# A change to a kernel

A Trainium2 kernel in raw Bass. Each change is traced through the code before it is run; then its result is given, and at the end why.

## The inputs

The reference program's inputs, by name, type and shape:

~~~text
L0_attn_a_x: float32 [4, 1024, 128]
L0_attn_a_Wq: float32 [128, 128]
L0_attn_a_Wk: float32 [128, 128]
L0_attn_a_Wv: float32 [128, 128]
L0_attn_a_Wo: float32 [128, 128]
L0_attn_b_Wq: float32 [128, 128]
L0_attn_b_bq: float32 [128]
L0_attn_b_Wk: float32 [128, 128]
L0_attn_b_bk: float32 [128]
L0_attn_b_Wv: float32 [128, 128]
L0_attn_b_bv: float32 [128]
L0_attn_b_Wa: float32 [16, 128]
L0_attn_b_ba: float32 [16]
L0_attn_b_Wb: float32 [16, 128]
L0_attn_b_bb: float32 [16]
L0_attn_b_conv_q: float32 [128, 1, 4]
L0_attn_b_conv_k: float32 [128, 1, 4]
L0_attn_b_conv_v: float32 [128, 1, 4]
L0_attn_b_Wo: float32 [128, 128]
L0_attn_b_bo: float32 [128]
L0_ffn_gate_w: float32 [128, 8]
L0_ffn_w1: float32 [8, 128, 256]
L0_ffn_w2: float32 [8, 256, 128]
L0_ffn_w3: float32 [8, 128, 256]
~~~

## The kernel

This version passes the check below. Parts that the changes do not touch are left out, as marked.

~~~python
from contextlib import ExitStack
import concourse.bass as bass
from concourse import mybir
F32 = mybir.dt.float32
BF16 = mybir.dt.bfloat16
ALU = mybir.AluOpType
ACT = mybir.ActivationFunctionType
AX = mybir.AxisListType
P = 128
H = 16
D = P // H
B = 4
S = 1024
N = B * S
NT = N // P
TB = S // P
CH = 512
NC_ = N // CH
CT = CH // P
LN_EPS = 1e-5
L2_EPS = 1e-6
NPART = 3
# ... lines 23 to 26 left out
GH = 4
NQ = H // GH
E, F = 8, 256
MF = F // P
VW = D + 1
class Count:
    def __init__(self, eng, sem, start=0):
        self.eng, self.sem, self.n = eng, sem, start
    def done(self, ins):
        ins.then_inc(self.sem, 1)
        self.n = self.n + 1
        self.eng.wait_ge(self.sem, self.n)
def wait_used(eng, sem, value):
    if not (isinstance(value, int) and value <= 0):
        eng.wait_ge(sem, value)
# ... lines 42 to 50 left out
class Mem:
    def __init__(self, nc, ctx, phase):
        self.nc, self.ctx, self.phase, self.used = nc, ctx, phase, []
    def sb(self, name, shape, dt=F32):
        return self.ctx.enter_context(self.nc.sbuf_tensor(f"{self.phase}_{name}", shape, dt))
    def ps(self, name, shape, dt=F32):
        return self.ctx.enter_context(self.nc.psum_tensor(f"{self.phase}_{name}", shape, dt))
    def sem(self, name):
        s = self.ctx.enter_context(self.nc.semaphore(f"{self.phase}_{name}"))
        self.used.append(s)
        return s
    def sems(self, name, n):
        return [self.sem(f"{name}{i}") for i in range(n)]
# ... lines 64 to 78 left out
def load_and_turn_weights(nc, g, ins):
    with ExitStack() as ctx:
# ... lines 81 to 96 left out
        s_chain = m.sem("chain")
# ... lines 98 to 120 left out
        def _(pool):
# ... lines 122 to 127 left out
            pool.affine_select(out=g.ident[:, :], in_=g.ident[:, :], compare_op=ALU.not_equal, fill=1.0,
                               base=0, pattern=[[-1, P]], channel_multiplier=1).then_inc(s_id, 1)
            for d in range(D):
                for i, w in enumerate([D / (D - 1), 1.0 / (D - 1)]):
                    v = g.varsel[:, i, 32 * i:32 * i + H]
                    pool.wait_ge(s_sel, 2 * d + i)
                    pool.affine_select(out=v, in_=v, compare_op=ALU.not_equal, fill=w, base=-H * d,
                                       pattern=[[-1, H]], channel_multiplier=1).then_inc(s_sel, 1)
# ... lines 136 to 160 left out
def bn_stats_of(nc, g, tile):
    if isinstance(tile, int):
        return nc.vector.bn_stats(g.stats[:, tile, :], g.x[:, tile, :])
    one = bass.ds(tile, 1)
    return nc.vector.bn_stats(g.stats[:, one, :].rearrange("p o s -> p (o s)"),
                              g.x[:, one, :].rearrange("p o c -> p (o c)"))
# ... lines 167 to 176 left out
        s_chain = m.sem("chain")
# ... lines 178 to 202 left out
def project_qkv(nc, g, scr):
    with ExitStack() as ctx:
# ... lines 205 to 216 left out
        s_xn = m.sems("xn", 2)
        s_turn = m.sems("turned", 2)
        s_xnT = m.sems("xnT", 2)
        s_proj = [m.sems(f"proj_{w}", 2) for w in "qk"]
        s_v = m.sems("v", 2)
        s_vout = m.sems("v_out", 2)
        s_sq = [m.sems(f"square_{w}", 2) for w in "qk"]
        s_p1 = [m.sems(f"part1_{w}", 2) for w in "qk"]
        s_r = [m.sems(f"rest_{w}", 2) for w in "qk"]
        s_p2 = [m.sems(f"part2_{w}", 2) for w in "qk"]
        s_p3 = [m.sems(f"part3_{w}", 2) for w in "qk"]
        s_var = m.sems("var", 2)
        s_v1 = m.sems("vpart1_", 2)
        s_vr = m.sems("vrest", 2)
        s_v2 = m.sems("vpart2_", 2)
        s_v3 = m.sems("vpart3_", 2)
        s_out = m.sems("stored", 2)
# ... lines 234 to 237 left out
        def _(pool):
            pool.memset(g.v1[:, :, :, D:VW], 1.0).then_inc(s_ones, 1)
            n = 1
            for op in (*g.q_op, *g.k_op):
                pool.wait_ge(s_ones, n)
                pool.memset(op[64:P, :, :].bitcast(mybir.dt.uint32), 0).then_inc(s_ones, 1)
# ... lines 244 to 249 left out
        def _(act):
            def normalise(i, p):
                wait_used(act, s_turn[p], i)
                for t in range(CT):
                    tile = (2 * i + p) * CT + t
                    ins = act.activation(xn[:, p, t, :], g.x[:, bass.ds(tile, 1), :], ACT.Identity,
                                         bias=g.nmr[:, bass.ds(tile, 1)], scale=g.rstd[:, bass.ds(tile, 1)])
                ins.then_inc(s_xn[p], 1)
            normalise(0, 0)
            def body(i, last):
                for p in range(2):
# ... lines 261 to 263 left out
                    for w in range(2):
# ... lines 265 to 267 left out
                        act.activation(parts[w][:, p, 0, :], ps_qk[w][p][:, :], ACT.Copy).then_inc(s_p1[w][p], 1)
                    for w in range(2):
                        act.wait_ge(s_r[w][p], i + 1)
                        act.activation(parts[w][:, p, 1, :], rest[w][:, p, :], ACT.Copy).then_inc(s_p2[w][p], 1)
                    act.wait_ge(s_var[p], i + 1)
                    act.activation(vparts[:, p, 0, :], ps_var[0:48, :], ACT.Copy).then_inc(s_v1[p], 1)
                    act.wait_ge(s_vr[p], i + 1)
                    act.activation(vparts[:, p, 1, :], vrest[:, p, :], ACT.Copy).then_inc(s_v2[p], 1)
            chunk_pairs(act, body)
        @block.tensor
        def _(pe):
            def turn(i, p):
                pe.wait_ge(s_xn[p], i + 1)
# ... lines 281 to 364 left out
def load_terms(sp, g, scr, b, s, i):
    heads, tok, row = slice(s * GH, (s + 1) * GH), slice(b * S, (b + 1) * S), i * NPART * K1
# ... lines 367 to 375 left out
STEPS = GH * TB
STRIP = 32
def attend(nc, g, scr):
    with ExitStack() as ctx:
# ... lines 380 to 466 left out
        def _(pe):
            def scores_for_max(b, s, a, k):
# ... lines 469 to 475 left out
                for c in range(P // STRIP):
                    at = qt * P + c * STRIP
# ... lines 478 to 482 left out
            def scores_for_prob(b, s, j):
                u = NQ * b + s
                half, kt, h = j // STEPS, j % STEPS // GH, j % GH
# ... lines 486 to 489 left out
                for c in range(P // STRIP):
                    at = kt * P + c * STRIP
# ... lines 492 to 494 left out
            def pv(b, s, v, part):
                u = NQ * b + s
                half, kt = v // TB, v % TB
# ... lines 498 to 512 left out
            def combine(b, s, half):
                u = NQ * b + s
                pe.wait_ge(s_acc, 2 * u + half + 1)
# ... lines 516 to 519 left out
            def turn_max(b, s):
# ... lines 521 to 524 left out
                pe.transpose(ps_acc[0][0:STEPS, 0:P], negmax[:, s % 2, :], g.ident[:, :]).then_inc(s_nmT, 1)
# ... lines 526 to 557 left out
        def _(act):
            def copy_acc(b, s, half, part):
                u = NQ * b + s
                if part == 0:
                    act.wait_ge(s_pv, 4 * TB * u + 2 * TB * (half + 1))
                    if not (b == 0 and s == 0):
                        act.wait_ge(s_comb, 2 * u + half - 1)
# ... lines 565 to 568 left out
            def take_max(u):
# ... lines 570 to 572 left out
                act.activation(nm_rows[:, :], ps_acc[0][0:STEPS, 0:P], ACT.Copy).then_inc(s_split, 1)
# ... lines 574 to 592 left out
        def _(dve):
# ... lines 594 to 600 left out
            def normalise(b, s, half):
                u = NQ * b + s
                dve.wait_ge(s_comb, 2 * u + half + 1)
                dve.reciprocal(rsum[:, half, :, :], comb[half][:, :, :, D]).then_inc(s_rsum, 1)
                dve.wait_ge(s_rsum, 2 * u + half + 1)
                tile = b * TB + half * CT
                out = g.o[:, tile:tile + CT, s * GH * D:(s + 1) * GH * D].rearrange("p t (g d) -> p t g d", g=GH)
                dve.tensor_tensor(out, comb[half][:, :, :, 0:D],
                                  rsum[:, half, :, :].unsqueeze(3).to_broadcast([P, CT, GH, D]),
                                  ALU.mult).then_inc(s_norm, 1)
# ... lines 611 to 627 left out
def project_out_a(nc, g, ins):
    with ExitStack() as ctx:
# ... lines 630 to 633 left out
        ps_y = [m.ps(f"ps_y{p}", [P, CH]) for p in range(2)]
# ... lines 635 to 648 left out
        def _(sp):
            for e in range(E):
                sp.dma_start(g.w_all[:, e, 0:F], ins["f_w1"][e]).then_inc(g.s_experts, 16)
                sp.dma_start(g.w_all[:, e, F:2 * F], ins["f_w3"][e]).then_inc(g.s_experts, 16)
                sp.dma_start(g.w_all[:, e, 2 * F:3 * F].rearrange("p (m c) -> p m c", m=MF),
                             ins["f_w2"][e].rearrange("(m p) c -> p m c", p=P)).then_inc(g.s_experts, 16)
        @block.scalar
        def _(act):
            def take_o(c):
                act.wait_ge(s_turn, c + 1)
                wait_used(act, s_y, c - 1)
                act.activation(oT[:, c % 2, :], ps_t[c % 2][:, :], ACT.Copy).then_inc(s_oT, 1)
            def take_x(c):
                act.wait_ge(s_xturn, c + 1)
                wait_used(act, s_log, c - 1)
                act.activation(xT[:, c % 2, :], ps_x[c % 2][:, :], ACT.Copy).then_inc(s_xT, 1)
# ... lines 665 to 713 left out
        def _(dve):
# ... lines 715 to 717 left out
            for c in range(NC_):
                dve.wait_ge(s_y, c + 1)
                xc = g.x[:, c * CT:(c + 1) * CT, :]
                dve.tensor_tensor(xc, xc, ps_y[c % 2][:, :].rearrange("p (t c) -> p t c", t=CT),
                                  ALU.add).then_inc(s_add, 1)
                dve.wait_ge(s_add, c + 1)
                for t in range(CT):
                    bn_stats_of(nc, g, c * CT + t)
            dve.wait_ge(s_log, NC_)
# ... lines 727 to 738 stand in the diff
    _, values = nc.values_load_multi_w_load_instructions(
        where, engines=[engine], min_val=0, max_val=max(NT * ROW, E * WE),
        skip_runtime_bounds_check_because="the plan is made of counts that the shapes bound")
    return values
def bounded(nc, value, low, high):
    return nc.s_assert_within(value, low, high,
                              skip_runtime_bounds_check_because="the plan is made of counts that the shapes bound")
def part_of(tile):
    return max(i for i in range(len(PARTS)) if PARTS[i] <= tile)
def moe(nc, g, ins, scr, phase, layer, norm_next, out=None):
    with ExitStack() as ctx:
        m = Mem(nc, ctx, phase)
        wall = g.w_all[:, :, :].rearrange("p e f -> p (e f)")
        xr = m.sb("xr", [P, NT, ROW])
# ... lines 753 to 758 left out
        earlier = m.sb("earlier", [P, P])
# ... lines 760 to 762 left out
        tile_back = m.sb("tile_back", [P, 1])
        unit = m.sb("unit", [P, NT])
        incid = m.sb("incid", [P, E, PAIRS])
        order = m.sb("order", [P, P])
        exp_f = m.sb("exp_f", [P, E])
        tile_b = m.sb("tile_b", [P, 1], BF16)
        exp_b = m.sb("exp_b", [P, E], BF16)
        left = m.sb("left", [P, NT, E])
        at = m.sb("at", [P, NT, E])
        hot = m.sb("hot", [P, 2, NT, E])
# ... lines 773 to 786 stand in the diff
        weight = m.sb("weight", [P, 2, NT])
        part = m.sb("part", [P, 2, NT, E])
        upper = m.sb("upper", [P, PAIRS])
        lower = m.sb("lower", [P, PAIRS])
        meets = m.sb("meets", [P, PAIRS])
        hits = m.sb("hits", [P, E, PAIRS])
        needed = m.sb("needed", [P, E])
        local = m.sb("local", [P, E])
        prefix = m.sb("prefix", [P, 1])
        upto = m.sb("upto", [P, E])
        turn_of = m.sb("turn_of", [P, E, P], BF16)
        w_f = m.sb("w_f", [1, NPASS])
        c_f = m.sb("c_f", [1, NPASS])
        row_at = m.sb("row_at", [1, NPASS], mybir.dt.int32)
# ... lines 801 to 818 stand in the diff
        s_var = m.sem("var")
        s_std = m.sem("std")
        s_nmr = m.sem("scales")
        s_xn = m.sem("xn")
        s_tables = m.sem("tables")
        s_incid = m.sem("incidence")
        s_earlier = m.sem("earlier")
        s_carry = m.sem("carry")
        s_clear = m.sem("cleared")
        s_chain = m.sem("route_chain")
        s_chosen = m.sem("chosen")
        s_pos = m.sem("positions")
        s_count = m.sem("tile_counts")
        s_prefix = m.sem("tile_prefix")
        s_turns = m.sem("pass_turns")
        s_passes = m.sem("passes")
        s_plan = m.sem("plan")
        s_gap = m.sem("gap")
        s_tanh = m.sem("tanh")
        s_weight = m.sem("weights_in_rows")
        s_ids = m.sem("ids_set")
        s_slot = m.sem("slots")
        s_scat, s_back = g.s_scat, g.s_back
        s_load = m.sems("tiles_loaded", len(PARTS) - 1)
        s_rid = m.sem("row_ids_loaded")
        s_gturn = m.sem("rows_turned")
        s_gT = m.sem("rowsT")
        s_wb = m.sem("weights_copied")
        s_up = m.sem("up")
        s_silu = m.sem("silu")
# ... lines 849 to 880 stand in the diff
            def count_up(t, **kw):
                return pool.iota(t, base=kw.get("base", 0), pattern=kw.get("pattern", [[0, 1]]),
                                 channel_multiplier=kw.get("lanes", 0), allow_small_or_imprecise_dtypes=True)
            count_up(rank[:, :], base=E, pattern=[[-1, E]]).then_inc(s_tables, 1)
            pool.memset(unit[:, :], 1.0).then_inc(s_tables, 1)
            pool.memset(earlier[:, :], 1.0).then_inc(s_earlier, 1)
# ... lines 887 to 894 stand in the diff
            pool.memset(carry[:, :, 0:1], 0.0).then_inc(s_carry, 1)
            count_up(tile_from[:, :], lanes=P).then_inc(s_tables, 1)
            count_up(tile_to[:, :], base=P, lanes=P).then_inc(s_tables, 1)
            pool.memset(incid[:, :, :], 0.0).then_inc(s_incid, 1)
            pool.wait_ge(s_incid, 1)
            for i in range(E - 1):
                pool.memset(incid[:, i, pairs_of(i)], 1.0).then_inc(s_incid, 1)
                for j, e in enumerate(range(E)[partners(i)]):
# ... lines 903 to 947 stand in the diff
                    mm = pe.matmul(ps_up[n % 3][:, i * P:(i + 1) * P], wbuf[:, n % 3, i * P:(i + 1) * P],
# ... lines 949 to 965 stand in the diff
            turn_rows(1)
            for n in range(NPASS):
                up(n, row)
                if n + 1 < NPASS:
# ... lines 970 to 976 stand in the diff
        @block.scalar
        def _(act):
            act.wait_ge(s_eps, 1)
# ... lines 980 to 993 stand in the diff
                return act.value_load(w_at[0:1, n:n + 1], min_val=0, max_val=(E - 1) * WE)
            def silu(n):
                act.wait_ge(s_up, n + 1)
                wait_used(act, s_h, n - 2)
                act.activation(gate[:, n % 3, :], ps_up[n % 3][:, 0:F], ACT.Silu).then_inc(s_silu, 1)
            act.wait_ge(g.s_experts, 16 * 3 * E)
            act.wait_ge(s_plan, 1)
            for n in range(3):
                copy_weights(n, start_of(n))
            for n in range(NPASS):
                if n + 3 < NPASS:
                    at0 = start_of(n + 3)
                silu(n)
                if n + 3 < NPASS:
                    copy_weights(n + 3, at0)
        @block.vector
        def _(dve):
            chain = Count(dve, s_chain)
            def also(op):
                op.then_inc(s_chain, 1)
                chain.n = chain.n + 1
# ... lines 1015 to 1028 left out
            def find_best():
                wide = lambda a: a.unsqueeze(2).to_broadcast([P, NT, E])
                ranks = rank[:, :].unsqueeze(1).to_broadcast([P, NT, E])
                for i, src in enumerate((g.raw[:, :, :], left[:, :, :])):
                    top, idx, is_top = best[:, i, :], index[:, i, :], hot[:, i, :, :]
                    chain.done(dve.tensor_reduce(top, src, AX.X, ALU.max))
                    chain.done(dve.tensor_tensor(at[:, :, :], src, wide(top), ALU.is_equal))
                    if i == 0:
                        dve.wait_ge(s_tables, 1)
                    chain.done(dve.tensor_tensor(at[:, :, :], at[:, :, :], ranks, ALU.mult))
                    chain.done(dve.tensor_reduce(idx, at[:, :, :], AX.X, ALU.max))
                    chain.done(dve.tensor_tensor(is_top, wide(idx), ranks, ALU.is_equal))
                    if i == 0:
                        chain.done(dve.scalar_tensor_tensor(out=left[:, :, :], in0=is_top, scalar=-3e38,
                                                            in1=src, op0=ALU.mult, op1=ALU.add))
                        scales()
                chain.done(dve.tensor_tensor(lead[:, :], best[:, 0, :], best[:, 1, :], ALU.subtract))
                dve.tensor_tensor(gap[:, 0, :], lead[:, :], g.rstd[:, :], ALU.mult)
                dve.scalar_tensor_tensor(out=gap[:, 1, :], in0=lead[:, :], scalar=-1.0, in1=g.rstd[:, :],
                                         op0=ALU.mult, op1=ALU.mult).then_inc(s_gap, 1)
                chain.done(dve.tensor_tensor(both[:, :, :], hot[:, 0, :, :], hot[:, 1, :, :], ALU.add))
# ... lines 1050 to 1060 stand in the diff
                chain.done(dve.tensor_tensor(part[:, :, :, :], hot[:, :, :, :],
                                             weight[:, :, :].unsqueeze(3).to_broadcast([P, 2, NT, E]), ALU.mult))
                dve.tensor_tensor(xr[:, :, COL_W:COL_W + E], part[:, 0, :, :], part[:, 1, :, :],
                                  ALU.add).then_inc(s_weight, 1)
            def pair_totals():
                dve.wait_ge(s_pos, 1)
                dve.wait_ge(s_tables, 2)
                chain.done(dve.tensor_tensor_scan(ends[:, :], unit[:, 0:PAIRS], total, 0.0, ALU.mult, ALU.add))
                chain.done(dve.tensor_tensor(base[:, :], ends[:, :], total, ALU.subtract))
                also(dve.tensor_tensor(member[:, :, 0:1], base[:, :].unsqueeze(2), before.unsqueeze(2), ALU.add))
            def experts_of_tiles():
                dve.wait_ge(s_tables, 4)
                also(dve.tensor_scalar(upper[:, :], ends[:, :], tile_to[:, 0:1], None, ALU.min))
                chain.done(dve.tensor_scalar(lower[:, :], base[:, :], tile_from[:, 0:1], None, ALU.max))
                chain.done(dve.tensor_tensor(meets[:, :], upper[:, :], lower[:, :], ALU.is_gt))
                dve.wait_ge(s_incid, 1 + E - 1 + PAIRS)
                chain.done(dve.tensor_tensor(hits[:, :, :], incid[:, :, :],
                                             meets[:, :].unsqueeze(1).to_broadcast([P, E, PAIRS]), ALU.mult))
                chain.done(dve.tensor_reduce(needed[:, :], hits[:, :, :], AX.X, ALU.max))
                dve.tensor_tensor_scan(local[:, :], unit[:, 0:E], needed[:, :], 0.0, ALU.mult,
                                       ALU.add).then_inc(s_count, 1)
            def places():
                dve.wait_ge(s_carry, 2)
                chain.done(dve.tensor_tensor_scan(place[:, :, :].rearrange("p k t -> p (k t)"),
# ... lines 1085 to 1091 stand in the diff
                dve.wait_ge(s_prefix, 1)
                chain.done(dve.tensor_copy(prefix[:, :], ps_prefix))
                dve.wait_ge(s_count, 1)
                chain.done(dve.scalar_tensor_tensor(out=upto[:, :], in0=local[:, :], scalar=prefix[:, 0:1],
                                                    in1=needed[:, :], op0=ALU.add, op1=ALU.mult))
                dve.wait_ge(s_tables, 5)
                dve.tensor_tensor(turn_of[:, :, :], order[:, :].unsqueeze(1).to_broadcast([P, E, P]),
# ... lines 1099 to 1105 stand in the diff
                                              in1=ps_exp[:, 0:NPASS], op0=ALU.mult, op1=ALU.add))
                also(dve.tensor_copy(pe_at[:, :, 0], row_at[:, :]))
                also(dve.tensor_copy(dve_at[:, :, 0], row_at[:, :]))
                chain.done(dve.tensor_scalar(w_at[:, :], w_f[:, :], float((COL_ZERO - COL_W) * WE), None, ALU.add))
                also(dve.tensor_copy(pe_at[:, :, 1], w_at[:, :]))
                chain.done(dve.tensor_scalar(dve_at[:, :, 1], c_f[:, :], float(COL_ZERO), None, ALU.add))
                dve.tensor_copy(w_f[:, :], w_at[:, :]).then_inc(s_plan, 1)
            spreads()
            find_best()
# ... lines 1115 to 1124 stand in the diff
                dve.tensor_copy(xgT[:, j * P:(j + 1) * P], ps_g[:, j % 4 * P:(j % 4 + 1) * P]).then_inc(s_gT, 1)
            def product(n):
                dve.wait_ge(s_silu, n + 1)
                wait_used(dve, s_y, n - 2)
                dve.tensor_tensor(hT[:, n % 3, :], gate[:, n % 3, :], ps_up[n % 3][:, F:2 * F],
# ... lines 1130 to 1136 stand in the diff
                dve.scalar_tensor_tensor(out=tile, in0=ps_y[n % 2][:, 0:P], scalar=xs_flat[:, bass.ds(col, 1)],
                                         in1=tile, op0=ALU.mult, op1=ALU.add).then_inc(s_sum, 1)
            dve.wait_ge(s_clear, 1)
            take_rows(0)
# ... lines 1141 to 1156 stand in the diff
K = 4
LEFT = K // 2
def project_conv(nc, g, scr, sumsq):
    with ExitStack() as ctx:
        m = Mem(nc, ctx, "conv")
        HB = S // CH
        UNITS = 3 * HB
# ... lines 1164 to 1170 left out
        ps_x = [m.ps(f"ps_x{i}", [P, CH]) for i in range(HB)]
        ps = [m.ps(f"ps{i}", [P, CH]) for i in range(3)]
        ps_g = [m.ps(f"ps_g{i}", [48, CH]) for i in range(HB)]
        ps_s = m.ps("ps_s", [P, 2, TB])
        s_pad = m.sem("padded")
        s_xn = m.sems("xn", HB)
        s_turn = m.sems("turned", HB)
# ... lines 1178 to 1184 left out
        s_y = m.sems("y", 3)
        s_z = m.sems("z", 3)
        s_sq = m.sems("squared", 2)
        s_sum = m.sem("summed")
        s_ss = m.sem("sums_out")
        s_out = m.sems("stored", 3)
# ... lines 1191 to 1202 left out
        def _(pe):
            def turn(b):
                for i in range(HB):
                    pe.wait_ge(s_xn[i], b + 1)
# ... lines 1207 to 1239 left out
        def _(act):
            def normalise(b):
                for i in range(HB):
                    wait_used(act, s_turn[i], b)
                    for t in range(CT):
                        tile = b * TB + i * CT + t
                        ins = act.activation(xn[:, i, t, :], g.x[:, bass.ds(tile, 1), :], ACT.Identity,
                                             bias=g.nmr[:, bass.ds(tile, 1)], scale=g.rstd[:, bass.ds(tile, 1)])
                    ins.then_inc(s_xn[i], 1)
            def first_silu(b, w):
                wait_used(act, s_y[w], b)
                for i in range(HB):
                    j = HB * w + i
                    act.wait_ge(s_mm, UNITS * b + j + 1)
                    act.activation(u[:, w, LEFT + i * CH:LEFT + (i + 1) * CH], ps[j % 3][:, :],
                                   ACT.Silu, bias=g.bias_qkv[:, w:w + 1]).then_inc(s_got, 1)
            def gates(b):
                wait_used(act, s_about, 32 * b)
                for i in range(HB):
                    act.wait_ge(s_gmm, HB * b + i + 1)
                    act.activation(ab[:, i, :], ps_g[i][:, :], ACT.Identity, bias=g.bias_ab[:, :]).then_inc(s_ab, 1)
            def second_silu(b, w):
                act.wait_ge(s_y[w], b + 1)
                wait_used(act, s_out[w], 16 * b)
                act.activation(z[:, w, :], y[:, w, :], ACT.Silu).then_inc(s_z[w], 1)
# ... lines 1265 to 1286 left out
        def _(dve):
# ... lines 1288 to 1304 left out
            def take_sums(b):
                dve.wait_ge(s_sum, b + 1)
                dve.tensor_copy(sumsq[:, :, bass.ds(b * TB, TB)], ps_s[:, :, :]).then_inc(s_ss, 1)
# ... lines 1308 to 1319 left out
        def _(sp):
# ... lines 1321 to 1325 left out
            def body(b, last):
                store_gates(b)
                for w in range(3):
                    sp.wait_ge(s_z[w], b + 1)
                    sp.dma_start(scr.qkv[w][:, bass.ds(b * S, S)], z[:, w, :]).then_inc(s_out[w], 16)
# ... lines 1331 to 1341 left out
def solve_and_scan(nc, g, scr, sumsq, q_scale, q, k_chan, a_chan):
    with ExitStack() as ctx:
# ... lines 1344 to 1378 left out
        s_chain = m.sem("chain")
# ... lines 1380 to 1382 left out
        s_win = m.sems("window_loaded", 2)
        s_step = m.sems("step", 2)
# ... lines 1385 to 1387 left out
        s_uout = m.sems("u_stored", 2)
        s_chan = m.sem("channels_loaded")
        s_kchan = m.sem("k_channels_loaded")
        HALF = P // 2
# ... lines 1392 to 1396 left out
        lanes = [(th, b, slice(HALF * th + H * b, HALF * th + H * (b + 1))) for th in range(2) for b in range(B)]
        NL = len(lanes)
        @block.sync
        def _(sp):
# ... lines 1401 to 1409 left out
            sp.dma_start(a_chan[:, :], scr.ab[0].unsqueeze(1).to_broadcast([H, D, N])).then_inc(s_chan, 16)
# ... lines 1411 to 1428 left out
            def load_w(w):
                p, src, tok, blocks, both = window(w)
# ... lines 1431 to 1433 left out
            def load_k(w):
                p, src, tok, blocks, both = window(w)
                for dst in both:
                    sp.dma_start(kd[dst, p, :, :], k[src, :, tok]).then_inc(s_win[p], 16)
            def load_v(w):
                p, src, tok, blocks, both = window(w)
# ... lines 1440 to 1468 left out
        def _(pe):
            pe.wait_ge(s_inv, 2)
            pe.transpose(ps_norm[0:NT, :], norm[:, 1, :], g.ident[:, :]).then_inc(s_turn, 1)
# ... lines 1472 to 1579 left out
        def _(act):
# ... lines 1581 to 1600 left out
            for th, b, lane in lanes:
                act.dma_start(k_scale[lane, :], scr.k_scale.rearrange("(b x t) -> x b t", b=B, x=2)[th, b]
                              .unsqueeze(0).to_broadcast([H, TH])).then_inc(s_ks, 16)
# ... lines 1604 to 1612 left out
def delta_out(nc, g, scr, q_scale, q, k, a):
    with ExitStack() as ctx:
# ... lines 1615 to 1627 left out
        ps_y = [m.ps(f"ps_y{i}", [P, CT, P]) for i in range(2)]
        s_in = m.sems("loaded", 4)
# ... lines 1630 to 1635 left out
        s_S = m.sem("S")
# ... lines 1637 to 1653 left out
        def _(pool):
            pool.memset(same[:, :, :], 1.0).then_inc(s_same, 1)
            pool.wait_ge(s_same, 1)
            pool.affine_select(out=same[:, :, :], in_=same[:, :, :], compare_op=ALU.is_ge, fill=0.0, base=0,
                               pattern=[[-D, H], [0, D]], channel_multiplier=1).then_inc(s_same, 1)
            pool.wait_ge(s_same, 2)
            pool.affine_select(out=same[:, :, :], in_=same[:, :, :], compare_op=ALU.is_ge, fill=0.0, base=D - 1,
                               pattern=[[D, H], [0, D]], channel_multiplier=-1).then_inc(s_same, 1)
# ... lines 1662 to 1671 left out
        def _(pe):
            pe.matmul(ps_y[0][:, 0, :], g.ones[0:1, :], g.bo_row[:, :], start=True, stop=True).then_inc(s_bo, 1)
# ... lines 1674 to 1796 left out
def build(nc, ins, out, stop=None):
    g, scr = Shared(), Shared()
    scr.terms = [nc.dram_tensor(f"terms_{w}", (NPART, K1, H, N), BF16, kind="Internal").ap() for w in "qk"]
    scr.qkv = [nc.dram_tensor(f"delta_{w}", (P, N), F32, kind="Internal").ap() for w in "qkv"]
    scr.ab = nc.dram_tensor("delta_ab", (2, H, N), F32, kind="Internal").ap()
    scr.k_scale = nc.dram_tensor("delta_k_scale", (N,), F32, kind="Internal").ap()
    scr.k = nc.dram_tensor("delta_k_normed", (P, N), F32, kind="Internal").ap()
    scr.xg = nc.dram_tensor("expert_rows", (N, ROW), F32, kind="Internal").ap()
    scr.xd = nc.dram_tensor("rows_and_out", (N, P), F32, kind="Internal").ap()
    scr.u = nc.dram_tensor("delta_u", (P, N), F32, kind="Internal").ap()
# ... lines 1807 to 1809 left out
        g.ident = m.sb("ident", [P, P])
# ... lines 1811 to 1820 left out
        g.s_experts = m.sem("experts_loaded")
# ... lines 1822 to 1880 left out
~~~

## The check

Each version is built for the chip and then run in the instruction-level simulator with its race detector on. The run must end, and the outputs must be finite and agree with the reference within bounds. A version can fail by a data race, a semaphore race, a deadlock, NaN or inf, wrong values, a read of memory that it has not written, or a refusal by the build. The simulator fills memory that was never written with NaN and refuses most reads of bytes that still belong to an earlier tile. The race detector takes semaphore waits and drains, with what follows from them, as order. Queue order serves between TensorE's matmuls and transposes, except in the row-tile case below; on another engine it does not order a compute instruction's write after an earlier compute instruction's read, whatever the distance. It also counts as data races, when nothing orders them, two engines on one PSUM bank and 32-partition quadrant, reads included; two matmuls from different row tiles of one tiling mode into one bank and quadrant; and two Pool instructions in which different Q7 cores both read or both write the same 16 partitions, the cores being counted from each operand's start partition. A wait on an engine's compute instruction covers its earlier compute instructions. Most reads of SBUF or PSUM bytes last written under another tensor's name are refused, padding included.

## Change 1, to the kernel above

~~~diff
--- before.py
+++ after.py
@@ -727,12 +727,14 @@
             dve.tensor_copy(g.raw[:, :, :], ps_z[:, 0:NT * E].rearrange("p (t e) -> p t e", e=E))
 PAIRS = E * (E - 1) // 2
 ROW0 = [i * (E - 1) - i * (i - 1) // 2 for i in range(E)]
-NPASS = 2 * NT + PAIRS - 1
+ND = 4
+NS = NT - ND
+NPASS = 2 * NS + PAIRS - 1
 COL_W, COL_ID, COL_ZERO, ROW = P, P + E, P + 12, 144
 PIECE = 4
 NPIECE = NT // PIECE
-PARTS = [0, 1, 2, 4, 8, 16, 24, 32]
-BACK = 8
+PARTS = [0, 1, 2, 4, 8, 16, 22, NS]
+BACK = 7
 WE = 3 * F
 ONES_AT = 8
 def two_loads(nc, where, engine):
@@ -773,14 +775,14 @@
         best = m.sb("best", [P, 2, NT])
         index = m.sb("index", [P, 2, NT])
         both = m.sb("both", [P, NT, E])
-        carry = m.sb("carry", [P, PAIRS, NT + 1])
-        member = m.sb("member", [P, PAIRS, NT + 1])
-        place = m.sb("place", [P, PAIRS, NT + 1])
-        picked = m.sb("picked", [P, PAIRS, NT])
+        carry = m.sb("carry", [P, PAIRS, NS + 1])
+        member = m.sb("member", [P, PAIRS, NS + 1])
+        place = m.sb("place", [P, PAIRS, NS + 1])
+        picked = m.sb("picked", [P, PAIRS, NS])
         chosen = m.sb("chosen", [P, PAIRS])
         ends = m.sb("ends", [P, PAIRS])
         base = m.sb("base", [P, PAIRS])
-        slot_f = m.sb("slot_f", [P, NT])
+        slot_f = m.sb("slot_f", [P, NS])
         lead = m.sb("lead", [P, NT])
         gap = m.sb("gap", [P, 2, NT])
         tanh = m.sb("tanh", [P, 2, NT])
@@ -801,18 +803,22 @@
         w_at = m.sb("w_at", [1, NPASS], mybir.dt.int32)
         pe_at = m.sb("pe_at", [1, NPASS, 2], mybir.dt.int32)
         dve_at = m.sb("dve_at", [1, NPASS, 2], mybir.dt.int32)
-        slot = m.sb("slot", [P, NT], mybir.dt.uint32)
-        ids = m.sb("ids", [P, NT, 2], mybir.dt.uint32)
-        xs = m.sb("xs", [P, NT, ROW])
+        slot = m.sb("slot", [P, NS], mybir.dt.uint32)
+        ids = m.sb("ids", [P, NS, 2], mybir.dt.uint32)
+        xs = m.sb("xs", [P, NS, ROW])
         xs_flat = xs[:, :, :].rearrange("p t o -> p (t o)")
-        xgT = m.sb("xgT", [P, NT * P])
+        xgT = m.sb("xgT", [P, NS * P])
         wbuf = m.sb("wbuf", [P, 3, 2 * F])
         gate = m.sb("gate", [P, 3, F])
         hT = m.sb("hT", [P, 3, MF * P])
-        y = m.sb("y", [P, NT * P])
+        y = m.sb("y", [P, NS * P])
+        xdT = m.sb("xdT", [P, CH])
+        gate_d = m.sb("gate_d", [P, 2, CH])
+        hT_d = m.sb("hT_d", [P, 2, MF, CH])
+        y_d = m.sb("y_d", [P, ND, P])
         ps_p = m.ps("ps_p", [P, CH])
         ps_g = m.ps("ps_g", [P, CH])
-        ps_up = [m.ps(f"ps_up{i}", [P, 2 * F]) for i in range(3)]
+        ps_up = [m.ps(f"ps_up{i}", [P, 2 * F]) for i in range(4)]
         ps_y = [m.ps(f"ps_y{i}", [P, CH]) for i in range(2)]
         s_kept = m.sem("x_kept")
         s_eps = m.sem("eps")
@@ -849,32 +855,47 @@
         s_h = m.sem("h")
         s_y = m.sem("y")
         s_sum = m.sem("y_summed")
-        s_home = m.sems("x_back", NT // BACK)
+        s_home = m.sems("x_back", NS // BACK)
+        s_dturn = m.sem("first_tiles_turned")
+        s_dT = m.sem("first_tilesT")
+        s_dup = m.sem("first_up")
+        s_dsilu = m.sem("first_silu")
+        s_dh = m.sem("first_h")
+        s_dy = m.sem("first_y")
+        s_dsum = m.sem("first_summed")
+        s_dadd = m.sem("first_added")
+        s_dout = m.sem("first_stored")
         block = m.block()
         before, total = ps_p[:, 0:PAIRS], ps_p[:, PAIRS:2 * PAIRS]
         ps_prefix = ps_p[:, 2 * PAIRS:2 * PAIRS + 1]
         ps_row, ps_exp = ps_p[0:1, P:2 * P], ps_p[0:1, 2 * P:3 * P]
         resid = scr.xd if out is None else out.rearrange("b s c -> (b s) c")
-        resid_tiles = resid.rearrange("(t p) c -> p t c", p=P)
-        landed = 16 * NT * (layer + 1)
+        resid_tiles = resid.rearrange("(p t) c -> p t c" if out is None else "(t p) c -> p t c", p=P)
+        per_tile, per_lane = (1, NT) if out is None else (P, 1)
+        landed = 16 * NS * (layer + 1)
         def partners(i):
             return slice(i + 1, E) if i % 2 == 0 else slice(E - 1, i, -1)
         def pairs_of(i):
             return slice(ROW0[i], ROW0[i] + E - 1 - i)
         @block.sync
         def _(sp):
-            sp.dma_start(resid_tiles, g.x[:, :, :]).then_inc(s_kept, 16)
+            sp.dma_start(resid_tiles[:, ND:, :], g.x[:, ND:, :]).then_inc(s_kept, 16)
             sp.wait_ge(s_scat, landed)
             for i, (at, end) in enumerate(zip(PARTS, PARTS[1:])):
                 sp.dma_start(xs[:, at:end, :], scr.xg[at * P:end * P, :].rearrange("(t p) o -> p t o", p=P)
                              ).then_inc(s_load[i], 16)
                 if i == 4:
-                    sp.dma_start(ids[:, :, :], scr.xg.bitcast(mybir.dt.uint32)[:, COL_ID:COL_ID + 2].rearrange(
+                    sp.dma_start(ids[:, :, :], scr.xg.bitcast(mybir.dt.uint32)[0:NS * P, COL_ID:COL_ID + 2].rearrange(
                         "(t p) o -> p t o", p=P)).then_inc(s_rid, 16)
+            if not norm_next:
+                sp.wait_ge(s_dadd, 1)
+                sp.dma_start(resid_tiles[:, 0:ND, :], g.x[:, 0:ND, :]).then_inc(s_dout, 16)
             sp.wait_ge(s_back, landed)
+            if not norm_next:
+                sp.wait_ge(s_dout, 16)
             if norm_next:
-                for i in range(NT // BACK):
-                    some = slice(i * BACK, (i + 1) * BACK)
+                for i in range(NS // BACK):
+                    some = slice(ND + i * BACK, ND + (i + 1) * BACK)
                     sp.dma_start(g.x[:, some, :], resid_tiles[:, some, :]).then_inc(s_home[i], 16)
         @block.gpsimd
         def _(pool):
@@ -887,8 +908,8 @@
             pool.wait_ge(s_earlier, 1)
             pool.affine_select(out=earlier[:, :], in_=earlier[:, :], compare_op=ALU.is_gt, fill=0.0,
                                base=0, pattern=[[1, P]], channel_multiplier=-1).then_inc(s_earlier, 1)
-            pool.iota(xr[:, :, COL_ID:COL_ID + 1].bitcast(mybir.dt.int32), pattern=[[P, NT], [0, 1]], base=0,
-                      channel_multiplier=1).then_inc(s_ids, 1)
+            pool.iota(xr[:, :, COL_ID:COL_ID + 1].bitcast(mybir.dt.int32), pattern=[[per_tile, NT], [0, 1]],
+                      base=0, channel_multiplier=per_lane).then_inc(s_ids, 1)
             pool.memset(xr[:, :, COL_ID + 1:ROW], 0.0).then_inc(s_ids, 1)
             pool.memset(carry[:, :, :], 1.0).then_inc(s_carry, 1)
             pool.wait_ge(s_carry, 1)
@@ -903,45 +924,77 @@
                     pool.memset(incid[:, e, ROW0[i] + j:ROW0[i] + j + 1], 1.0).then_inc(s_incid, 1)
             count_up(order[:, :], base=1, pattern=[[1, P]]).then_inc(s_tables, 1)
             count_up(exp_f[:, :], base=COL_W - COL_ZERO, pattern=[[1, E]]).then_inc(s_tables, 1)
-            count_up(tile_back[:, :], base=-(NT - 1) * P, lanes=P).then_inc(s_tables, 1)
+            count_up(tile_back[:, :], base=-(NS - 1) * P, lanes=P).then_inc(s_tables, 1)
             pool.wait_ge(s_tables, 7)
             pool.tensor_copy(tile_b[:, :], tile_back[:, :]).then_inc(s_tables, 1)
             pool.tensor_copy(exp_b[:, :], exp_f[:, :]).then_inc(s_tables, 1)
             pool.memset(y[:, :], 0.0).then_inc(s_clear, 1)
             pool.wait_ge(s_ids, 2)
-            pool.wait_ge(s_xn, NPIECE)
             pool.wait_ge(s_weight, 1)
             pool.wait_ge(s_slot, 1)
-            for t in range(NT):
-                pool.indirect_dma_start(scr.xg, bass.IndirectOffsetOnAxis(slot[:, t:t + 1], 0), xr[:, t, :],
+            for t in range(NS):
+                pool.wait_ge(s_xn, (ND + t) // PIECE + 1)
+                pool.indirect_dma_start(scr.xg, bass.IndirectOffsetOnAxis(slot[:, t:t + 1], 0), xr[:, ND + t, :],
                                         None).then_inc(s_scat, 16)
             pool.wait_ge(s_kept, 16)
             pool.wait_ge(s_rid, 16)
-            for t in range(NT):
+            for t in range(NS):
                 pool.wait_ge(s_sum, min(2 * t + PAIRS + 1, NPASS))
                 pool.indirect_dma_start(resid, bass.IndirectOffsetOnAxis(ids[:, t, 0:1], 0), y[:, t * P:(t + 1) * P],
                                         None, compute_op=ALU.add).then_inc(s_back, 16)
         @block.tensor
         def _(pe):
+            def first_up(u):
+                e, i = u // MF, u % MF
+                wait_used(pe, s_dh, u - 1)
+                for half in range(2):
+                    at0 = e * WE + half * F + i * P
+                    mm = pe.matmul(ps_up[(2 * u + half) % 4][:, :], wall[:, at0:at0 + P], xdT[:, :],
+                                   start=True, stop=True)
+                mm.then_inc(s_dup, 1)
+            def first_down(e):
+                pe.wait_ge(s_dh, MF * (e + 1))
+                wait_used(pe, s_dsum, e - 1)
+                for t in range(ND):
+                    for i in range(MF):
+                        at0 = e * WE + 2 * F + i * P
+                        mm = pe.matmul(ps_y[e % 2][:, t * P:(t + 1) * P], hT_d[:, e % 2, i, t * P:(t + 1) * P],
+                                       wall[:, at0:at0 + P], start=(i == 0), stop=(i == MF - 1))
+                mm.then_inc(s_dy, 1)
+            pe.wait_ge(s_xn, 1)
+            for t in range(ND):
+                mm = pe.transpose(ps_g[:, t * P:(t + 1) * P], xr[:, t, 0:P], g.ident[:, :])
+            mm.then_inc(s_dturn, 1)
+            pe.wait_ge(g.s_experts, 16 * 3 * E)
+            pe.wait_ge(s_dT, 1)
+            first_up(0)
+            first_up(1)
             pe.wait_ge(s_earlier, 2)
             pe.wait_ge(s_chosen, 1)
             pe.matmul(before, earlier[:, :], chosen[:, :], start=True, stop=True)
             pe.matmul(total, g.ones[:, :], chosen[:, :], start=True, stop=True).then_inc(s_pos, 1)
-            pe.wait_ge(s_count, 1)
-            pe.matmul(ps_prefix, earlier[:, :], local[:, E - 1:E], start=True, stop=True).then_inc(s_prefix, 1)
-            pe.wait_ge(s_turns, 1)
-            pe.wait_ge(s_tables, 9)
-            for e in range(E):
-                pe.matmul(ps_row, tile_b[:, :], turn_of[:, e, :], start=(e == 0), stop=(e == E - 1))
-            for e in range(E):
-                mm = pe.matmul(ps_exp, exp_b[:, e:e + 1], turn_of[:, e, :], start=(e == 0), stop=(e == E - 1))
-            mm.then_inc(s_passes, 1)
+            for e in range(1, E):
+                first_up(2 * e)
+                first_up(2 * e + 1)
+                first_down(e - 1)
+                if e == 1:
+                    pe.wait_ge(s_count, 1)
+                    pe.matmul(ps_prefix, earlier[:, :], local[:, E - 1:E], start=True, stop=True).then_inc(s_prefix, 1)
+                if e == 2:
+                    pe.wait_ge(s_turns, 1)
+                    pe.wait_ge(s_tables, 9)
+                    for j in range(E):
+                        pe.matmul(ps_row, tile_b[:, :], turn_of[:, j, :], start=(j == 0), stop=(j == E - 1))
+                    for j in range(E):
+                        mm = pe.matmul(ps_exp, exp_b[:, j:j + 1], turn_of[:, j, :], start=(j == 0), stop=(j == E - 1))
+                    mm.then_inc(s_passes, 1)
+            first_down(E - 1)
             def turn_rows(j):
                 pe.wait_ge(s_load[part_of(j)], 16)
                 wait_used(pe, s_gT, j)
                 pe.transpose(ps_g[:, j % 4 * P:(j % 4 + 1) * P], xs[:, j, 0:P], g.ident[:, :]).then_inc(s_gturn, 1)
             def up(n, row):
-                pe.wait_ge(s_gT, min(n // 2 + 1, NT))
+                pe.wait_ge(s_gT, min(n // 2 + 1, NS))
                 pe.wait_ge(s_wb, n + 1)
                 wait_used(pe, s_h, n - 2)
                 for i in range(2 * MF):
@@ -949,17 +1002,18 @@
                                    xgT[:, bass.ds(row, P)], start=True, stop=True)
                 mm.then_inc(s_up, 1)
             def down(n, at0):
+                if n == 0:
+                    pe.wait_ge(s_dsum, E)
                 pe.wait_ge(s_h, n + 1)
                 wait_used(pe, s_sum, n - 1)
                 for i in range(MF):
                     mm = pe.matmul(ps_y[n % 2][:, 0:P], hT[:, n % 3, i * P:(i + 1) * P],
                                    wall[:, bass.ds(at0 + (2 * F + i * P), P)], start=(i == 0), stop=(i == MF - 1))
                 mm.then_inc(s_y, 1)
-            pe.wait_ge(g.s_experts, 16 * 3 * E)
             pe.wait_ge(s_plan, 1)
             def addresses(n):
                 at = two_loads(nc, pe_at[0:1, n, :], nc.tensor.engine)
-                return bounded(nc, at[0], 0, (NT - 1) * P), bounded(nc, at[1], 0, (E - 1) * WE)
+                return bounded(nc, at[0], 0, (NS - 1) * P), bounded(nc, at[1], 0, (E - 1) * WE)
             row, start = addresses(0)
             starts = {0: start}
             turn_rows(0)
@@ -970,7 +1024,7 @@
                     row, starts[n + 1] = addresses(n + 1)
                 if n >= 2:
                     down(n - 2, starts.pop(n - 2))
-                if n % 2 == 0 and n // 2 + 2 < NT:
+                if n % 2 == 0 and n // 2 + 2 < NS:
                     turn_rows(n // 2 + 2)
             for n in (NPASS - 2, NPASS - 1):
                 down(n, starts.pop(n))
@@ -980,14 +1034,30 @@
             act.wait_ge(s_var, 1)
             act.activation(std[:, :], var[:, :], ACT.Sqrt, bias=eps[:, :], scale=1.0 / P).then_inc(s_std, 1)
             act.wait_ge(s_nmr, 1)
-            for q in range(NPIECE):
+            def normalise(q):
                 for tile in range(q * PIECE, (q + 1) * PIECE):
                     op = act.activation(xr[:, tile, 0:P], g.x[:, tile, :], ACT.Identity,
                                         bias=g.nmr[:, tile:tile + 1], scale=g.rstd[:, tile:tile + 1])
                 op.then_inc(s_xn, 1)
-                if q == 2:
-                    act.wait_ge(s_gap, 1)
-                    act.activation(tanh[:, :, :], gap[:, :, :], ACT.Tanh, scale=0.5).then_inc(s_tanh, 1)
+            def first_silu(e):
+                for u in (2 * e, 2 * e + 1):
+                    act.wait_ge(s_dup, u + 1)
+                    wait_used(act, s_dh, u - 1)
+                    act.activation(gate_d[:, u % 2, :], ps_up[2 * u % 4][:, :], ACT.Silu).then_inc(s_dsilu, 1)
+            normalise(0)
+            normalise(1)
+            act.wait_ge(s_dturn, 1)
+            act.activation(xdT[:, :], ps_g[:, :], ACT.Copy).then_inc(s_dT, 1)
+            normalise(2)
+            act.wait_ge(s_gap, 1)
+            act.activation(tanh[:, :, :], gap[:, :, :], ACT.Tanh, scale=0.5).then_inc(s_tanh, 1)
+            first_silu(0)
+            normalise(3)
+            normalise(4)
+            for e in range(1, E):
+                first_silu(e)
+                if 4 + e < NPIECE:
+                    normalise(4 + e)
             def copy_weights(n, at0):
                 act.activation(wbuf[:, n % 3, :], wall[:, bass.ds(at0, 2 * F)], ACT.Copy).then_inc(s_wb, 1)
             def start_of(n):
@@ -1050,11 +1120,11 @@
             def count_pairs():
                 for i in range(E - 1):
                     n = E - 1 - i
-                    also(dve.tensor_tensor(member[:, pairs_of(i), 1:NT + 1],
-                                           both[:, :, i:i + 1].rearrange("p t o -> p o t").to_broadcast([P, n, NT]),
-                                           both[:, :, partners(i)].rearrange("p t e -> p e t"), ALU.mult))
+                    also(dve.tensor_tensor(member[:, pairs_of(i), 1:NS + 1],
+                                           both[:, ND:, i:i + 1].rearrange("p t o -> p o t").to_broadcast([P, n, NS]),
+                                           both[:, ND:, partners(i)].rearrange("p t e -> p e t"), ALU.mult))
                 dve.wait_ge(s_chain, chain.n)
-                dve.tensor_reduce(chosen[:, :], member[:, :, 1:NT + 1], AX.X, ALU.add).then_inc(s_chosen, 1)
+                dve.tensor_reduce(chosen[:, :], member[:, :, 1:NS + 1], AX.X, ALU.add).then_inc(s_chosen, 1)
             def weigh():
                 dve.wait_ge(s_tanh, 1)
                 chain.done(dve.tensor_scalar(weight[:, :, :], tanh[:, :, :], 0.5, 0.5, ALU.mult, ALU.add))
@@ -1085,7 +1155,7 @@
                                                   carry[:, :, :].rearrange("p k t -> p (k t)"),
                                                   member[:, :, :].rearrange("p k t -> p (k t)"), 0.0,
                                                   ALU.mult, ALU.add))
-                chain.done(dve.tensor_tensor(picked[:, :, :], member[:, :, 1:NT + 1], place[:, :, 1:NT + 1], ALU.mult))
+                chain.done(dve.tensor_tensor(picked[:, :, :], member[:, :, 1:NS + 1], place[:, :, 1:NS + 1], ALU.mult))
                 chain.done(dve.tensor_reduce(slot_f[:, :], picked[:, :, :].rearrange("p k t -> p t k"), AX.X, ALU.add))
                 dve.tensor_scalar(slot[:, :], slot_f[:, :], -1.0, None, ALU.add).then_inc(s_slot, 1)
             def order_passes():
@@ -1099,7 +1169,7 @@
                                   upto[:, :].unsqueeze(2).to_broadcast([P, E, P]), ALU.is_equal).then_inc(s_turns, 1)
             def read_plan():
                 dve.wait_ge(s_passes, 1)
-                also(dve.tensor_scalar(row_at[:, :], ps_row[:, 0:NPASS], float((NT - 1) * P), None, ALU.add))
+                also(dve.tensor_scalar(row_at[:, :], ps_row[:, 0:NPASS], float((NS - 1) * P), None, ALU.add))
                 chain.done(dve.tensor_scalar(w_f[:, :], ps_exp[:, 0:NPASS], float(E - 1 - (COL_ZERO - COL_W)), float(WE),
                                              ALU.min, ALU.mult))
                 also(dve.scalar_tensor_tensor(out=c_f[:, :], in0=row_at[:, :], scalar=ROW / P,
@@ -1115,10 +1185,44 @@
             count_pairs()
             weigh()
             pair_totals()
+            places()
+            def first_product(u):
+                dve.wait_ge(s_dsilu, u + 1)
+                wait_used(dve, s_dy, u // MF - 1)
+                dve.tensor_tensor(hT_d[:, u // MF % 2, u % MF, :], gate_d[:, u % 2, :],
+                                  ps_up[(2 * u + 1) % 4][:, :], ALU.mult).then_inc(s_dh, 1)
+            def first_sum(e):
+                dve.wait_ge(s_dy, e + 1)
+                wait_used(dve, s_dsum, e)
+                for t in range(ND):
+                    weight = xr[:, t, COL_W + e:COL_W + e + 1]
+                    part_y = ps_y[e % 2][:, t * P:(t + 1) * P]
+                    if e == 0:
+                        op = dve.tensor_scalar(y_d[:, t, :], part_y, weight, None, ALU.mult)
+                    else:
+                        op = dve.scalar_tensor_tensor(out=y_d[:, t, :], in0=part_y, scalar=weight, in1=y_d[:, t, :],
+                                                      op0=ALU.mult, op1=ALU.add)
+                op.then_inc(s_dsum, 1)
+            first_product(0)
+            first_product(1)
             experts_of_tiles()
-            places()
-            order_passes()
-            read_plan()
+            dve.wait_ge(s_weight, 1)
+            for e in range(1, E):
+                first_product(2 * e)
+                first_product(2 * e + 1)
+                first_sum(e - 1)
+                if e == 1:
+                    order_passes()
+                if e == 3:
+                    read_plan()
+            first_sum(E - 1)
+            dve.wait_ge(s_dsum, E)
+            dve.wait_ge(s_xn, 1)
+            dve.tensor_tensor(g.x[:, 0:ND, :], g.x[:, 0:ND, :], y_d[:, :, :], ALU.add).then_inc(s_dadd, 1)
+            if norm_next:
+                dve.wait_ge(s_dadd, 1)
+                for t in range(ND):
+                    bn_stats_of(nc, g, t)
             dve.wait_ge(s_plan, 1)
             def take_rows(j):
                 dve.wait_ge(s_gturn, j + 1)
@@ -1130,7 +1234,7 @@
                                   ALU.mult).then_inc(s_h, 1)
             def add(n):
                 at = two_loads(nc, dve_at[0:1, n, :], nc.vector.engine)
-                row, col = bounded(nc, at[0], 0, (NT - 1) * P), bounded(nc, at[1], COL_W, (NT - 1) * ROW + COL_ZERO)
+                row, col = bounded(nc, at[0], 0, (NS - 1) * P), bounded(nc, at[1], COL_W, (NS - 1) * ROW + COL_ZERO)
                 dve.wait_ge(s_y, n + 1)
                 wait_used(dve, s_sum, n)
                 tile = y[:, bass.ds(row, P)]
@@ -1141,16 +1245,16 @@
             take_rows(1)
             for n in range(NPASS):
                 product(n)
-                if n % 2 == 0 and n // 2 + 2 < NT:
+                if n % 2 == 0 and n // 2 + 2 < NS:
                     take_rows(n // 2 + 2)
                 if n >= 2:
                     add(n - 2)
             for n in (NPASS - 2, NPASS - 1):
                 add(n)
             if norm_next:
-                for i in range(NT // BACK):
+                for i in range(NS // BACK):
                     dve.wait_ge(s_home[i], 16)
-                    for t in range(i * BACK, (i + 1) * BACK):
+                    for t in range(ND + i * BACK, ND + (i + 1) * BACK):
                         bn_stats_of(nc, g, t)
 def moe_layer(nc, g, ins, scr, phase, layer, norm_next, out=None):
     moe(nc, g, ins, scr, phase + "_moe", layer, norm_next, out)
~~~

### Trace

1. Diff by hunk.
 - Constants: ND=4, NS=28, NPASS=2·28+28−1=83; PARTS ends 22, 28; BACK=7.
 - Tiles: `carry`, `member`, `place`, `picked`, `slot_f`, `slot`, `ids`, `xs`, `xgT`, `y` shrink from 32 to 28 tiles. New `xdT`, `gate_d`, `hT_d`, `y_d`. `ps_up` goes from 3 to 4 banks.
 - Semaphores: nine new ones, `s_dturn` to `s_dout`; `s_home` becomes 28//7=4; `landed` uses NS. `resid_tiles` gets a "(p t)" layout when `out is None`.
 - SP: keeps and reloads only tiles 4..31; stores tiles 0..3 after `s_dadd` when there is no next norm.
 - Pool: ids iota by `per_tile`, `per_lane`; scatters and accumulates 28 tiles; the `s_xn` wait goes per tile.
 - PE: dense `first_up`/`first_down` for tiles 0..3, interleaved with the routing matmuls.
 - ACT: `normalise` pieces are interleaved with `first_silu`.
 - DVE: `count_pairs` uses tiles from ND; `places()` moves ahead of `experts_of_tiles()`; dense products and sums are added; `order_passes` and `read_plan` move into the loop.

2. Sizes. PSUM: `ps_p` 1, `ps_g` 1, `ps_up` 4, `ps_y` 2, 8 banks in all, exactly the 8 of 2 KiB that exist. SBUF per partition: new 2048+4096+8192+2048=16384 bytes; saved about 2304 (`xs`), 2048 (`xgT`), 2048 (`y`), and about 1.8 KB in the pair tables. Net growth is near 8 KB; the full total cannot be formed because allocations are left out. NPASS=83 fits the 128 columns of `ps_row`.

3. PARTS and BACK. `zip(PARTS, PARTS[1:])` gives 7 pieces, the last 22..28, and `s_load` has 7 semaphores. `part_of(27)` is index 6. Reload: i=0 takes 4..10, i=3 takes 25..31. All tiles from ND are covered once.

4. Residual layout. With `out is None`, element [p,t] sits at row p·32+t; the iota gives t·1+p·32. With `out`, row t·128+p; the iota gives 128t+p. Both agree. Can the SP store of tiles 0..3 meet the Pool accumulates? The accumulated rows carry ids of tiles 4..31, so the rows are disjoint.

5. Pool `s_xn` waits. t=0 waits for 4//4+1=2, t=14 for 18//4+1=5, t=27 for 31//4+1=8. Each matches the piece holding tile ND+t. ACT reaches piece 7 at e=3, since 4+e runs 5, 6, 7.

6. `ps_up` reuse. u=0 writes banks 0 and 1, u=1 writes 2 and 3, u=2 writes 0 and 1 after `s_dh`≥1. `first_product(0)` reads bank 1 and waited for `s_dsilu`≥1, which covers ACT's read of bank 0. u=15 waits for `s_dh`≥14, that is product 13, the last user of banks 2 and 3. The bank sharing closes.

7. `gate_d` and `hT_d`. `first_silu` at u=2 overwrites `gate_d[:,0]` after `s_dh`≥1. `first_product(4)` overwrites `hT_d[:,0]` after `s_dy`≥4//2−1=1, so `first_down(0)` is done. At u=15 the wait is 6, which covers `first_down(5)`, the previous user of slot 1.

8. `ps_y` and `y_d`. `first_down(2)` waits for `s_dsum`≥1. `first_sum(e)` waits `s_dsum`≥e before it re-reads `y_d`, and e=0 only writes it. `down(0)` waits for `s_dsum`≥8. `xr` weight columns are read after `dve.wait_ge(s_weight, 1)`.

9. `ps_g` and `g.x`. PE transposes four tiles after `s_xn`≥1; ACT copies after `s_dturn`; PE has waited for `s_dT` before `turn_rows(0)`. DVE's `g.x[:, 0:ND]` write follows `s_xn`≥1, which covers ACT's reads of tiles 0..3, and the kept store no longer reads them.

10. Deadlock? PE `first_up(0)` and `first_up(1)` need `s_dT`, which needs only piece 0 and the transposes. `first_silu(0)` comes after the tanh, whose `s_gap` comes from `find_best`. At e=1 PE waits `s_count`, which DVE gives after products 0 and 1. At e=1 DVE's `order_passes` waits `s_prefix`, issued after `first_down(0)`, which needs `s_dh`≥2 only. At e=2 PE waits `s_turns`, given at DVE's e=1; `read_plan` at e=3 waits `s_passes` from PE's e=2. There is no cycle.

11. `ps_p` sharing. `before` and `total` are read in `pair_totals`; PE writes `ps_prefix` after `s_count`, on a later DVE instruction, so those reads are covered. `ps_row` follows `s_turns`, which comes after the `prefix` copy.

12. Moved call: `pair_totals()` then `places()`. `pair_totals` ends with `also(dve.tensor_tensor(member[:, :, 0:1], base[:, :].unsqueeze(2), before.unsqueeze(2), ALU.add))`. `also` does `op.then_inc(s_chain, 1)` and raises `chain.n`, with no wait. Its other user, `count_pairs`, has to add `dve.wait_ge(s_chain, chain.n)` by hand.

13. Which wait now stands between that write and the next reader? `places` opens with `dve.wait_ge(s_carry, 2)`, whose increments come from Pool's two `carry` memsets and say nothing of DVE. Its first instruction is `tensor_tensor_scan(place..., carry..., member[:, :, :]...)`, which reads all 29 columns of `member`, column 0 included. The `chain.done` around it waits only after the scan is issued.

14. Before the change `experts_of_tiles()` stood between. Its `also(upper)` and then `chain.done(lower)` waited on `s_chain` at the full `chain.n`, which counts the `member` increment. The move puts that wait after `places`, so it was removed from this path.

15. Could queue order serve? The Trainium skill (VectorE: DVE Perf Modes) states that the drain does not make a same-engine read-after-write safe: without a semaphore the next op can read stale data. The check takes waits and drains as order and, between compute instructions, grants queue order only to TensorE's matmuls and transposes, except in the row-tile case. Column 0 of `member` is therefore written and read by two consecutive DVE instructions that nothing orders.

16. Remaining neighbours. `experts_of_tiles` after `places` reads `ends` and `base`, both waited for by `chain.done`. `bn_stats_of` on tiles 0..3 follows `dve.wait_ge(s_dadd, 1)`. The new transposes and matmuls write fp32 PSUM of at most 512 columns, which is legal.

17. Weighing. The dense path's buffers and waits close, and no cycle appears. The unordered read of `member[:, :, 0:1]` in the scan is present on every schedule, early in the first MoE phase. Left-out SBUF totals leave a small chance of a refusal at build. The forecast is a data race in SBUF on `member`.

Verdict before the run: it fails with a data race (chance of passing: 5 in 100).

### Result

The version failed with a data race.

~~~text
RaceCondition: Single-core race (core 0)
READ(moe1_moe_member) without proper synchronization with prior op WRITE(moe1_moe_member) which is DVE instruction #790, but this READ is only synchronized with DVE instructions through #789.
Prior Instruction I-22593 : DVE TensorTensor wait:S[moe1_moe_route_chain]>=29 out=[dt.float32@moe1_moe_member_set:[[812, 128], [29, 28]]] in=[dt.float32@moe1_moe_base_set:[[28, 128], [1, 28]], dt.float32@moe1_moe_ps_p_set:[[512, 128], [1, 28]]] op=AluOpType.add  update:S[moe1_moe_route_chain]++1
Current Instruction I-22595 : DVE TensorScalarPtr wait:S[moe1_moe_carry]>=2 out=[dt.float32@moe1_moe_place_set:[[812, 128], [1, 812]]] in=[dt.float32@moe1_moe_carry_set:[[812, 128], [1, 812]], 0, dt.float32@moe1_moe_member_set:[[812, 128], [1, 812]]] op0=AluOpType.mult reverse0=False op1=AluOpType.add reverse1=False apply_transpose=False is_tensor_scalar_addr=False is_scalar_tensor_tensor=True is_tensor_tensor_scan=True negate_second_output=False  update:S[moe1_moe_route_chain]++1
~~~

## Trying a fix

Steps 12 to 15 found it. The message's WRITE is DVE instruction #790, the `also(...)` on `member[:, :, 0:1]`; the READ, I-22595, is the scan in `places()`, synchronized only through #789. Making that write `chain.done` supplies the missing `s_chain` wait.

~~~diff
--- before.py
+++ after.py
@@ -1138,5 +1138,5 @@
                 chain.done(dve.tensor_tensor_scan(ends[:, :], unit[:, 0:PAIRS], total, 0.0, ALU.mult, ALU.add))
                 chain.done(dve.tensor_tensor(base[:, :], ends[:, :], total, ALU.subtract))
-                also(dve.tensor_tensor(member[:, :, 0:1], base[:, :].unsqueeze(2), before.unsqueeze(2), ALU.add))
+                chain.done(dve.tensor_tensor(member[:, :, 0:1], base[:, :].unsqueeze(2), before.unsqueeze(2), ALU.add))
             def experts_of_tiles():
                 dve.wait_ge(s_tables, 4)
~~~

`chain.done` keeps the same single increment and adds a wait for the full `chain.n`, so the scan in `places()` starts after column 0 has landed. No count or buffer changes, and the wait needs only earlier DVE work, so it adds no deadlock. The risk left is a second fault in the dense path that the early stop hid; its waits on `ps_up`, `ps_y`, `hT_d` and `y_d` close when recounted, so a pass is likely. Chance of passing: 85 in 100.

The patched version passed the check.

The patched version passed, so the simulator shows no second fault behind the first; it was not run on a chip. The patch cures the fault: the write of column 0 is now waited for before the scan. A `dve.wait_ge(s_chain, chain.n)` at the head of `places()` would serve as well.

## Why change 1 failed

The rule comes from the check's text, by which waits and drains are order and queue order serves between TensorE's matmuls and transposes, except in the row-tile case, and from the VectorE page of the Trainium skill that step 15 names. Before the change, the `chain.done` on `lower` in `experts_of_tiles()` protected the scan. A chip is exposed too: the scan could take a stale start and give wrong scatter slots. Which elements would be stale was not run.

The trace in hindsight. Step 14, on the wait lost with the reordered call, decided the case. One claim is wrong: step 12 says "Its other user, `count_pairs`", but `also` is used in `experts_of_tiles` and `read_plan` as well, and step 14 itself quotes the first of these. Step 10's "needs only piece 0 and the transposes" is too narrow: on the ACT queue `normalise(1)` stands before the copy that gives `s_dT`, and the PE also waits for `g.s_experts` before `first_up(0)`. Neither makes a cycle. These figures recount correctly: 83 passes, 29 columns, `s_xn` waits of 2, 5 and 8, and 16384 new bytes.

Step 2's SBUF doubt rested on left-out allocations; reaching the simulator settles it. Step 17's "first MoE phase" is not printed; the message says only moe1. The pass of the patched version supports the trace's checks of deadlock and `ps_up` reuse in the simulator. The trace named no second fault, and none showed.

To carry over. When calls on one VectorE queue are reordered, list for each unwaited write (here `also`) the next reader and the next writer of its bytes, and for each unwaited read the next writer of its bytes, with the wait now between them; a wait that lived inside the call moved away no longer covers it.
